# A change to a kernel

A Trainium2 kernel in raw Bass. Each change is traced through the code before it is run; then its result is given, and at the end why.

## The inputs

From the reference program:

~~~python
kernel_name = 'mk_hybrid_d1_jaxref_r8_083d00'
~~~

The reference program's inputs, by name, type and shape:

~~~text
L0_attn_a_x: float32 [32, 256, 128]
L0_attn_a_rel_pos: float32 [16, 256]
L0_attn_a_in_proj_w: float32 [384, 128]
L0_attn_a_in_proj_b: float32 [384]
L0_attn_a_out_w: float32 [128, 128]
L0_attn_a_out_b: float32 [128]
L0_attn_a_w1: float32 [512, 128]
L0_attn_a_b1: float32 [512]
L0_attn_a_w2: float32 [128, 512]
L0_attn_a_b2: float32 [128]
L0_attn_a_ln1_g: float32 [128]
L0_attn_a_ln1_b: float32 [128]
L0_attn_a_ln2_g: float32 [128]
L0_attn_a_ln2_b: float32 [128]
L0_attn_b_Wz: float32 [128, 128]
L0_attn_b_bz: float32 [128]
L0_attn_b_Wh: float32 [128, 128]
L0_attn_b_bh: float32 [128]
L0_attn_b_gamma: float32 [128]
L0_attn_b_beta: float32 [128]
L0_ffn_router_w: float32 [8, 128]
L0_ffn_gate_w: float32 [8, 128, 256]
L0_ffn_gate_b: float32 [8, 256]
L0_ffn_up_w: float32 [8, 128, 256]
L0_ffn_up_b: float32 [8, 256]
L0_ffn_down_w: float32 [8, 256, 128]
L0_ffn_down_b: float32 [8, 128]
~~~

## The kernel

This version passes the check below. Parts that the changes do not touch are left out, as marked.

~~~python
import concourse.bass as bass
from concourse import mybir
from contextlib import ExitStack, contextmanager
F32 = mybir.dt.float32
F32R = mybir.dt.float32r
BF16 = mybir.dt.bfloat16
F16 = mybir.dt.float16
I32 = mybir.dt.int32
U32 = mybir.dt.uint32
ALU = mybir.AluOpType
ACT = mybir.ActivationFunctionType
AXX = mybir.AxisListType.X
P = 128
# ... lines 14 to 28 left out
def moments(nc, ch, stats, mom):
    ch.mark(nc.vector.tensor_tensor(mom[:, 0, :], stats[:, :, 1], stats[:, :, 4], ALU.add))
    ch.mark(nc.vector.tensor_tensor(mom[:, 1, :], stats[:, :, 1], stats[:, :, 4], ALU.subtract))
    ch.step(nc.vector.tensor_tensor(mom[:, 2, :], stats[:, :, 2], stats[:, :, 5], ALU.add))
    ch.mark(nc.vector.tensor_scalar(mom[:, 0, :], mom[:, 0, :], 0.5, None, ALU.mult))
    ch.step(nc.vector.tensor_tensor(mom[:, 1, :], mom[:, 1, :], mom[:, 1, :], ALU.mult))
    ch.step(nc.vector.scalar_tensor_tensor(mom[:, 3, :], mom[:, 2, :], 4.0 / P, mom[:, 1, :], ALU.mult, ALU.add))
# ... lines 36 to 47 left out
        self.B, self.S, self.E = x.shape
# ... lines 49 to 62 left out
def build(nc, ins, out):
    s = Shapes(ins["L0_attn_a_x"], ins["L0_attn_a_rel_pos"], ins["L0_attn_a_w1"], ins["L0_ffn_gate_w"])
    assert s.E == P and s.QT == 2 and s.H == 16 and s.HD == 8 and s.NE == 8
    with ExitStack() as kept:
# ... lines 67 to 77 left out
        region = Region(kept.enter_context(nc.sbuf_tensor("region", [P, s.REGION], F32)),
                        kept.enter_context(nc.sbuf_tensor("region_r", [P, s.REGION_R], F32R)))
# ... lines 80 to 100 left out
class Dispatch:
    def __init__(self, nc, ctx, s, tag, w, share):
        self.nc, self.s, self.w, self.share, self.last = nc, s, w, share, 0
        def sb(name, shape, dt=F32):
            return ctx.enter_context(nc.sbuf_tensor(tag + name, shape, dt))
# ... lines 106 to 112 left out
        self.index_f, self.index = sb("d_index_f", [P, 2, 4]), sb("d_index", [P, 2, 2, 4], I32)
# ... lines 114 to 133 left out
    def members(self, ch):
        ch.wait(self.last)
        return self.nc.vector.tensor_tensor(self.member[:], self.hot[:, 0], self.hot[:, 1], ALU.add)
# ... lines 137 to 139 left out
    def shares(self, ch, ex):
        V, share, den, second = self.nc.vector, self.share, self.den, ex[:, :, 1]
        ch.step(V.reduce_sum(self.sums[:], ex, AXX))
        ch.step(V.tensor_scalar(den[:], self.sums[:], 1e-9, 1.0, ALU.mult, ALU.add))
        ch.step(V.tensor_tensor(den[:], den[:], second, ALU.add))
# ... lines 145 to 154 left out
    def add_base(self, ch, ranks):
        ch.wait(self.last)
        self.then(ch, self.nc.vector.tensor_tensor(self.pos[:], ranks[:, 0:4 * self.s.NE].rearrange("p (t e) -> p t e", e=self.s.NE),
                                                   self.per_expert(self.base[:]), ALU.add))
        ch.wait(self.last)
    def move_base(self, ranks):
        return self.nc.vector.tensor_tensor(self.base[:], self.base[:], ranks[:, 4 * self.s.NE:5 * self.s.NE], ALU.add)
# ... lines 162 to 175 left out
    def pick_places(self, ch, ring):
        ch.wait(self.last)
        return self.nc.vector.tensor_copy(self.index[:, ring], self.index_f[:])
def slot_tables(nc, ctx, s, tag, w):
    def sb(name, shape, dt=F32):
        return ctx.enter_context(nc.sbuf_tensor(tag + name, shape, dt))
# ... lines 182 to 189 left out
    def make(ch):
# ... lines 191 to 194 left out
        ch.step(V.tensor_scalar(tiles_i[:], count[:], float(s.Q - 1), None, ALU.add))
        ch.step(V.tensor_scalar(tiles_i[:], tiles_i[:], 8, None, ALU.arith_shift_right))
        ch.step(V.tensor_copy(tiles_f[:], tiles_i[:]))
        ch.step(V.tensor_tensor_scan(ends[:], unit[:], tiles_f[:], 0.0, ALU.mult, ALU.add))
# ... lines 199 to 203 left out
        ch.step(V.scalar_tensor_tensor(st_f[:], ex_f[:], float(s.CAP // s.Q), st_f[:], ALU.mult, ALU.add))
# ... lines 205 to 211 left out
        ch.step(V.scalar_tensor_tensor(ex_w[:, 0:ST // 4 - 1], ex_h[:, 1:ST // 4], float(NE ** 4), ex_h[:, 0:ST // 4 - 1],
                                       ALU.mult, ALU.add))
        return V.tensor_copy(w["expert"][:], ex_w[:])
    return make
def attention(nc, ctx, s, ins, xres, ident, identb, w, z, region, share, slots_dram, pads_dram):
    H, HD, FF, B = s.H, s.HD, s.FF, s.B
    LANE = 32
    PAIRS = H // 2
# ... lines 220 to 223 left out
    BK = 3 * P
    ON_PE = ()
    ON_DVE = tuple(j for j in range(PAIRS) if j not in ON_PE)
    def sb(name, shape, dt=F32):
        return ctx.enter_context(nc.sbuf_tensor(name, shape, dt))
    def sem(name):
        return ctx.enter_context(nc.semaphore(name))
# ... lines 231 to 242 left out
    assert len(ON_DVE) == PAIRS
    bias32 = part(2 * PAIRS * BK).rearrange("p (h q) -> p h q", q=BK)
    biashi = sb("biashi", [P, max(1, 2 * len(ON_PE)), BK], F32R)
    biaslo = sb("biaslo", [P, max(1, 2 * len(ON_PE)), BK], F32R)
# ... lines 247 to 252 left out
    def plain(j):
        return slice(2 * ON_DVE.index(j), 2 * ON_DVE.index(j) + 2)
    def parts(j):
        return slice(2 * ON_PE.index(j), 2 * ON_PE.index(j) + 2)
    x_dram = ins["L0_attn_a_x"].rearrange("b (t p) e -> p (b t) e", p=P)
    with ExitStack() as c2:
        def sb2(name, shape, dt=F32):
            return c2.enter_context(nc.sbuf_tensor(name, shape, dt))
        def sem2(name):
            return c2.enter_context(nc.semaphore(name))
# ... lines 263 to 296 left out
        with nc.Block() as block:
# ... lines 298 to 316 left out
            def _(act):
# ... lines 318 to 336 left out
                for j in range(PAIRS):
                    act.wait_ge(taken, 3 + j + 1)
                    if j in ON_DVE:
                        nc.scalar.copy(biasb[:, 2 * j:2 * j + 2, :], bias32[:, plain(j), 0:2 * P])
                        nc.scalar.copy(bias32[:, plain(j), 2 * P:BK], bias32[:, plain(j), 0:P])
                    else:
                        nc.scalar.copy(biasb[:, 2 * j:2 * j + 2, :], biashi[:, parts(j), 0:2 * P].bitcast(F32))
                        nc.scalar.copy(biashi[:, parts(j), 2 * P:BK], biashi[:, parts(j), 0:P].bitcast(F32))
                        nc.scalar.copy(biaslo[:, parts(j), 2 * P:BK], biaslo[:, parts(j), 0:P].bitcast(F32))
# ... lines 346 to 380 left out
            def _(dve):
# ... lines 382 to 397 left out
                        ch.mark(nc.vector.tensor_copy(wqkv[:, c * s.E + j:(c + 1) * s.E:4],
                                                      pw[0][:, c * s.E + 4 * HD * j:c * s.E + 4 * HD * (j + 1)]))
                ch.step(nc.vector.tensor_copy(wqkv[:, 2 * s.E:], pw[0][:, 2 * s.E:3 * s.E]))
                nc.vector.tensor_copy(wo[:], pw[0][:, 3 * s.E:4 * s.E]).then_inc(taken, 1)
                dve.wait_ge(full, 2)
                ch.step(nc.vector.tensor_copy(w1[:], pw[1][:]))
                nc.vector.tensor_copy(w2[:].rearrange("p c e -> p (c e)"), pw[2][:]).then_inc(taken, 1)
                dve.wait_ge(full, 3)
                ch.step(nc.vector.tensor_tensor(bvcol[:], pw[0][:, FF // P + 2:FF // P + 3], inbcol[:, 2:3], ALU.add))
                nc.vector.tensor_scalar(bvrows[:], ones[:], bvcol[:], None, ALU.mult).then_inc(taken, 1)
                ch.step(nc.vector.tensor_tensor(bqk[:], pw[0][:, FF // P:FF // P + 2], inbcol[:, 0:2], ALU.add))
                ch.step(nc.vector.tensor_scalar(bqk[:, 0:1], bqk[:, 0:1], HD ** -0.5, None, ALU.mult))
                ch.step(nc.vector.tensor_tensor(b1[:], pw[0][:, 0:FF // P], b1ld[:], ALU.add))
                ch.step(nc.vector.tensor_scalar(wqkv[:], wqkv[:], gcol[:, 0:1], None, ALU.mult))
                ch.step(nc.vector.tensor_scalar(wqkv[:, 0:s.E], wqkv[:, 0:s.E], HD ** -0.5, None, ALU.mult))
                ch.step(nc.vector.tensor_scalar(w1[:], w1[:], gcol[:, 2:3], None, ALU.mult))
                ch.step(nc.vector.tensor_copy(w1hi[:], w1[:]))
                nc.vector.tensor_tensor(w1lo[:], w1[:], w1hi[:].bitcast(F32), ALU.subtract)
                dve.wait_ge(full, 4)
                nc.vector.tensor_tensor(outb[:], outb[:], pw[3][:, 0:s.E], ALU.add)
                nc.vector.tensor_copy(w["router"][:], pw[3][:, s.E:s.E + s.NE])
                for j in range(PAIRS):
                    dve.wait_ge(full, 5 + j)
                    src = pw[1 + j % 2][:].rearrange("p (h q) -> p h q", h=2)
                    if j in ON_DVE:
                        nc.vector.tensor_copy(bias32[:, plain(j), 0:2 * P], src).then_inc(taken, 1)
                    else:
                        ch.step(nc.vector.tensor_copy(biashi[:, parts(j), 0:2 * P], src))
                        nc.vector.tensor_tensor(biaslo[:, parts(j), 0:2 * P], src, biashi[:, parts(j), 0:2 * P].bitcast(F32),
                                                ALU.subtract).then_inc(taken, 1)
            @block.tensor
            def _(pe):
                pe.wait_ge(loaded, 16 * (NLOADS + 1))
                pe.wait_ge(filled, 2)
                for c in range(4):
                    last = nc.tensor.transpose(pw[0][:, c * P:(c + 1) * P], wrow[:, c, :], ident[:])
                last.then_inc(full, 1)
                for c in range(4):
                    nc.tensor.transpose(pw[1][:, c * P:(c + 1) * P], wrow[:, 4 + c, :], ident[:])
                for c in range(4):
                    last = nc.tensor.transpose(pw[2][:, c * P:(c + 1) * P], w2row[:, c * P:(c + 1) * P], ident[:])
                last.then_inc(full, 1)
                pe.wait_ge(taken, 2)
                nc.tensor.transpose(pw[3][:, s.E:s.E + s.NE], rrow[:], ident[0:s.NE, 0:s.NE])
                for c in range(3):
                    nc.tensor.matmul(pw[0][:, FF // P + c:FF // P + c + 1], wqkv[:, c * s.E:(c + 1) * s.E], gcol[:, 1:2],
                                     start=True, stop=True)
                for c in range(FF // P):
                    last = nc.tensor.matmul(pw[0][:, c:c + 1], w1[:, c * P:(c + 1) * P], gcol[:, 3:4],
                                            start=True, stop=True)
                last.then_inc(full, 1)
                pe.wait_ge(taken, 3)
                nc.tensor.matmul(pw[3][:, 0:s.E], bvrows[:], wo[:], start=True, stop=True).then_inc(full, 1)
                pe.wait_ge(rel_tab, 16)
                for j in range(PAIRS):
                    if j >= 2:
                        pe.wait_ge(taken, 3 + j - 1)
                    nc.tensor.matmul(pw[1 + j % 2][:], anti[:],
                                     hank[:, 2 * j:2 * j + 2, :].rearrange("p h q -> p (h q)"),
                                     start=True, stop=True).then_inc(full, 1)
    xn = sb("xn", [P, 2, s.E])
    xnT = sb("xnT", [P, 2 * P])
    xlb = sb("xlb", [P, RING, 2, s.E])
    hi, lo = (part(4 * P, F32R).rearrange("p (c q) -> p c q", c=2) for _ in range(2))
    maxhi = sb("maxhi", [H, 2 * P], F32R)
    maxlo = sb("maxlo", [H, 2 * P], F32R)
    stats = sb("stats", [P, 2, 6])
    mv = sb("mv", [P, RING, 2, 2])
    arg = sb("arg", [P, 2, 2])
    rs = sb("rs", [P, RING, 2, 2])
    stats2 = sb("stats2", [P, 2, 6])
    mv2 = sb("mv2", [P, 2, 2])
    arg2 = sb("arg2", [P, 2])
    rs2 = sb("rs2", [P, 2])
    mx = sb("mx", [P, RING, H, 3])
    mq = sb("mq", [P, H])
    ebuf = sb("ebuf", [P, 2, 2, BK])
    exps = ebuf[:].rearrange("p n h q -> p (n h q)")[:, 0:8 * s.TILES].rearrange("p (t e) -> p t e", e=8)
    p32 = part(8 * BK).rearrange("p (n h q) -> p n h q", n=4, h=2)
    later = ExpertWeights(nc, ctx, s, ins, ident, w, region)
# ... lines 478 to 483 stand in the diff
    xb2 = sb("xb2", [P, 2, s.E])
    ysum = sb("ysum", [P, 2, s.E])
    xm = sb("xm", [P, 2, s.E])
    xmhi, xmlo = sb("xmhi", [P, 2 * P], F32R), sb("xmlo", [P, 2 * P], F32R)
    stats3, mv3, arg3, rs3 = sb("stats3", [P, 2, 6]), sb("mv3", [P, 2, 2]), sb("arg3", [P, 2]), sb("rs3", [P, 2])
    dT = sb("dT", [P, 2 * P])
    hT = sb("hT", [P, FF // P, 2 * P])
    score_banks = ctx.enter_context(nc.psum_tensor("score_banks", [P, 2, 512], F32))
    max_banks = ctx.enter_context(nc.psum_tensor("max_banks", [P, 2, 512], F32))
    bankTW = ctx.enter_context(nc.psum_tensor("bankTW", [P, 2, 512], F32))
    bankO = ctx.enter_context(nc.psum_tensor("bankO", [P, 2, 512], F32))
    def bankT(lo=0, hi=512):
        return bankTW[:, 0, lo:hi]
    def bankW(lo=0, hi=512):
        return bankTW[:, 1, lo:hi]
    T_full, T_free, W_full, W_free = sem("T_full"), sem("T_free"), sem("W_full"), sem("W_free")
    scores_full, scores_free = sem("scores_full"), sem("scores_free")
    maxed_full, maxed_free = sem("maxed_full"), sem("maxed_free")
    spread, max_spread = sem("spread"), sem("max_spread")
    hi_ready, lo_ready, maxhi_ready, max_ready = sem("hi_ready"), sem("lo_ready"), sem("maxhi_ready"), sem("max_ready")
    exped, weighed, O_taken = sem("exp_done"), sem("pv_done"), sem("O_taken")
    arg1_ready, rs1_ready, xn_ready, xlb_ready, xl_ready = (sem("arg1_ready"), sem("rs1_ready"), sem("xn_ready"),
                                                            sem("xlb_ready"), sem("xl_ready"))
    arg2_ready, rs2_ready = sem("arg2_ready"), sem("rs2_ready")
    xm_ready, ysum_ready = sem("xm_ready"), sem("ysum_ready")
    xm_high, arg3_ready, rs3_ready, d_normed = sem("xm_high"), sem("arg3_ready"), sem("rs3_ready"), sem("d_normed")
    d_compared, d_sorted, d_exped, d_chosen, d_placed, d_relabelled = (
        sem("d_compared"), sem("d_sorted"), sem("d_exped"), sem("d_chosen"), sem("d_placed"), sem("d_relabelled"))
    scattered = [[sem(f"d_scattered{k}_{g}") for g in range(2)] for k in range(2)]
    vchain, gchain = sem("attn_vector_steps"), sem("attn_gpsimd_steps")
    tabled, padded, z_loaded = sem("tables_made"), sem("rows_padded"), sem("z_loaded")
    FIRST, FULL = -3, 8
    T_USES = {"xmT": 2, "up": 2, "ot": 1, "row": 4, "oT": 1, "max": -1, "project": -3}
    W_USES = {"project": -2, "up": 2, "ot": 1, "router": 4, "norm": -3, "rank": 5, "att": 1, "down": 2}
    def exists(c):
        return 0 <= c < B
    def uses_of(order, b):
        return [u for u, at in order.items() if exists(b - at) and (u != "rank" or (b - at) % 2 == 1)]
    def use(order, name, c):
        b = c + order[name]
        return sum(len(uses_of(order, e)) for e in range(FIRST, b)) + uses_of(order, b).index(name)
    def useT(name, c):
        return use(T_USES, name, c)
    def useW(name, c):
        return use(W_USES, name, c)
    BODIES = range(FIRST, B + FULL)
    OFF_PE = tuple(j for j in range(PAIRS) if j not in ON_PE)
    def wait_exp(engine, c, j):
        if j in ON_PE:
            engine.wait_ge(scores_free, 8 * c + j + 1)
        else:
            engine.wait_ge(exped, len(OFF_PE) * c + OFF_PE.index(j) + 1)
    def half_of_ebuf(c, j):
        return (len(ON_DVE) * c + ON_DVE.index(j)) % 2
    def some(n):
        return n > 0
    def group(c):
        return c // 2 if exists(c) and c % 2 == 1 else None
    UPPER, LOWER = ((0, 1), (0, 2)), (2, 1)
    COPIES = 2 * 3 + 1
    def rows(h):
        return slice(LANE * (h % 4), LANE * (h % 4 + 1))
    def heads(t):
        return t.rearrange("p t (h d) -> p (t h) d", d=HD)
    def tiles(b):
        return xres[:, bass.ds(2 * b, 2), :]
    def tile(b, t):
        return xres[:, bass.ds(2 * b + t, 1), :].rearrange("p a e -> p (a e)")
    with nc.Block() as block:
        @block.tensor
        def _(pe):
            def takeT(name, c):
                n = useT(name, c)
                if some(n):
                    pe.wait_ge(T_free, n)
            def takeW(name, c):
                n = useW(name, c)
                if some(n):
                    pe.wait_ge(W_free, n)
            def norm_T(c):
# ... lines 564 to 592 left out
            def scores_for_max(c, n, j):
# ... lines 594 to 600 left out
                for hh in range(2):
                    h = 2 * j + hh
                    nc.tensor.matmul(r[:, hh, 0:P], biasb[:, h, P:2 * P], identb[:], start=True, stop=False,
                                     skip_group_check=True)
                    nc.tensor.matmul(r[:, hh, P:2 * P], biasb[:, h, 0:P], identb[:], start=False, stop=False,
                                     skip_group_check=True)
                    nc.tensor.matmul(r[:, hh, 2 * P:BK], biasb[:, h, 0:P], identb[:], start=False, stop=False,
                                     skip_group_check=True)
                for hh in range(2):
                    h = 2 * j + hh
                    nc.tensor.matmul(r[:, hh, 0:2 * P], qs[n][rows(h), h // 4, P:2 * P], ks[n][rows(h), h // 4, :],
                                     start=False, stop=True, skip_group_check=True)
                for hh in range(2):
                    h = 2 * j + hh
                    last = nc.tensor.matmul(r[:, hh, 2 * P:BK], qs[n][rows(h), h // 4, 0:P],
                                            ks[n][rows(h), h // 4, 0:P], start=False, stop=True, skip_group_check=True)
                last.then_inc(maxed_full, 1)
            def scores(c, n, j):
                if not exists(c):
                    return
                r = score_banks
                if j == 0:
                    pe.wait_ge(max_spread, 32 * (c + 1))
                if some(8 * c + j):
                    pe.wait_ge(scores_free, 8 * c + j)
                on_pe = j in ON_PE
                if on_pe:
                    for hh in range(2):
                        h = 2 * ON_PE.index(j) + hh
                        nc.tensor.matmul(r[:, hh, 0:BK], identr[:], biashi[:, h, :], start=True, stop=False,
                                         skip_group_check=True)
                        nc.tensor.matmul(r[:, hh, 0:BK], identr[:], biaslo[:, h, :], start=False, stop=False,
                                         skip_group_check=True)
                for hh in range(2):
                    h = 2 * j + hh
                    nc.tensor.matmul(r[:, hh, 0:2 * P], ks[n][rows(h), h // 4, 0:P], qs[n][rows(h), h // 4, :],
                                     start=not on_pe, stop=True, skip_group_check=on_pe)
                for hh in range(2):
                    h = 2 * j + hh
                    last = nc.tensor.matmul(r[:, hh, 2 * P:BK], ks[n][rows(h), h // 4, P:2 * P],
# ... lines 641 to 643 left out
            def weigh(c, n, g):
# ... lines 645 to 652 left out
                for kt in range(2):
                    for i in range(4):
                        h = 4 * g + i
                        out, cols = (lo, slice(0, 2 * P)) if kt == 0 else (lo + P, slice(2 * P, BK))
# ... lines 657 to 779 left out
                weigh(b, n, 1)
                router(b - 4)
                out_T(b - 1)
                scores(b, n, 6)
                scores_for_max(b + 2, before, 0)
                norm_T(b + 3)
                weigh(b, n, 2)
                rank(b - 5)
                max_T(b + 1, after)
                scores_for_max(b + 2, before, 1)
                scores(b, n, 7)
                out_proj(b - 1)
                project_q(b + 3)
                scores_for_max(b + 2, before, 2)
                mlp_down(b - 2, 0)
                mlp_down(b - 2, 1)
            for b in BODIES:
                body(b, b % RING)
            pe.wait_ge(scores_free, 8 * B)
            later.turn_biases(pe, score_banks[:, 0, :])
        @block.vector
        def _(dve):
            ch = Chain(dve, vchain)
            def norm_stats(c):
                if not exists(c):
                    return
                if some(c - RING + 1):
                    dve.wait_ge(xl_ready, c - RING + 1)
                    dve.wait_ge(xn_ready, c - RING + 1)
                for t in range(2):
                    ch.mark(nc.vector.bn_stats(stats[:, t, :], tile(c, t)))
                ch.wait(ch.base + ch.n)
            def norm_moments(c, n):
                if not exists(c):
                    return
                for t in range(2):
                    last = ch.mark(nc.vector.bn_aggr(mv[:, n, t, :], stats[:, t, :]))
                ch.wait(last)
                if some(c):
                    dve.wait_ge(rs1_ready, c)
                nc.vector.tensor_scalar(arg[:, 0, :], mv[:, n, :, 1], 1.0, EPS, ALU.mult, ALU.add)
                nc.vector.tensor_scalar(arg[:, 1, :], mv[:, n, :, 1], 1.0 + EPS, EPS * EPS, ALU.mult, ALU.add).then_inc(arg1_ready, 1)
            def take_q(c):
                if not exists(c):
                    return
                dve.wait_ge(hi_ready, 2 * c + 1)
                nc.vector.scalar_tensor_tensor(lo[:, 0, :], bankT(0, 2 * P), bqk[:, 0:1], hi[:, 0, :].bitcast(F32),
                                               ALU.add, ALU.subtract).then_inc(T_free, 1)
            def take_k(c):
                if not exists(c):
                    return
                dve.wait_ge(hi_ready, 2 * c + 2)
                nc.vector.scalar_tensor_tensor(lo[:, 1, :], bankW(0, 2 * P), bqk[:, 1:2], hi[:, 1, :].bitcast(F32),
                                               ALU.add, ALU.subtract).then_inc(W_free, 1)
            def reduce_max(c, n, j):
                if not exists(c):
                    return
                dve.wait_ge(maxed_full, 8 * c + j + 1)
                places = 4 * (2 * j % 4) + j // 2
                nc.vector.reduce_max(mx[:, n, places:places + 5:4, :],
                                     max_banks[:, :, 0:BK].rearrange("p h (k c) -> p h k c", k=3), AXX).then_inc(maxed_free, 1)
            def merge_max(c, n):
                if not exists(c):
                    return
                if some(c):
                    dve.wait_ge(maxhi_ready, c)
                dve.wait_ge(maxed_free, 8 * c + 8)
                nc.vector.tensor_tensor(mq[:], mx[:, n, :, 0], mx[:, n, :, 1], ALU.max).then_inc(max_ready, 1)
            def take_max(c):
                if not exists(c):
                    return
                dve.wait_ge(maxhi_ready, c + 1)
                nc.vector.scalar_tensor_tensor(maxlo[:], bankTW[0:H, 0, 0:2 * P], -1.0, maxhi[:].bitcast(F32),
                                               ALU.mult, ALU.subtract).then_inc(T_free, 1)
            def add_mask(c, j):
                if not exists(c) or j not in ON_DVE:
                    return
                dve.wait_ge(scores_full, 8 * c + j + 1)
                i = ON_DVE.index(j)
                if i >= 2:
# ... lines 860 to 867 stand in the diff
                dve.wait_ge(T_full, useT("ot", c) + 1)
                dve.wait_ge(W_full, useW("ot", c) + 1)
                turned = bankTW[:].rearrange("p t (h c) -> p (t h) c", c=VW)
                ch.step(nc.vector.reciprocal(rden[:], turned[:, :, HD:HD + 1]))
                for t, free in ((0, T_free), (1, W_free)):
                    nc.vector.tensor_tensor(onrm[:, t, :].rearrange("p (h d) -> p h d", d=HD), turned[:, t * H:(t + 1) * H, 0:HD],
                                            rden[:, t * H:(t + 1) * H, :].broadcast_to([P, H, HD]), ALU.mult).then_inc(free, 1)
            def second_norm(c, n):
                if not exists(c):
                    return
                dve.wait_ge(W_full, useW("att", c) + 1)
                dve.wait_ge(xlb_ready, c + 1)
                if some(c):
                    dve.wait_ge(ysum_ready, c)
                    dve.wait_ge(xm_ready, c)
                nc.vector.tensor_tensor(y1[:].rearrange("p t e -> p (t e)"), bankW(0, 2 * P),
                                        xlb[:, n, :, :].rearrange("p t e -> p (t e)"), ALU.add).then_inc(W_free, 1)
                dve.wait_ge(W_free, useW("att", c) + 1)
                for t in range(2):
                    last = ch.mark(nc.vector.bn_stats(stats2[:, t, :], y1[:, t, :]))
                ch.wait(last)
            def second_moments(c):
                if not exists(c):
                    return
                for t in range(2):
                    last = ch.mark(nc.vector.bn_aggr(mv2[:, t, :], stats2[:, t, :]))
                ch.wait(last)
                if some(c):
                    dve.wait_ge(rs2_ready, c)
                nc.vector.tensor_scalar(arg2[:], mv2[:, :, 1], 1.0, EPS, ALU.mult, ALU.add).then_inc(arg2_ready, 1)
            def finish(c):
                if not exists(c):
                    return
                dve.wait_ge(W_full, useW("down", c) + 1)
                dve.wait_ge(ysum_ready, c + 1)
                nc.vector.tensor_tensor(tiles(c).rearrange("p t e -> p (t e)"), bankW(0, 2 * P),
                                        ysum[:].rearrange("p t e -> p (t e)"), ALU.add).then_inc(W_free, 1)
            def take_low_xm(c):
                if not exists(c):
                    return
                dve.wait_ge(xm_high, c + 1)
                nc.vector.tensor_tensor(xmlo[:], bankT(0, 2 * P), xmhi[:].bitcast(F32), ALU.subtract).then_inc(T_free, 1)
            def row_stats(c):
                if not exists(c):
                    return
                dve.wait_ge(W_free, useW("down", c) + 1)
                if some(c):
                    dve.wait_ge(d_normed, c)
                for t in range(2):
                    ch.mark(nc.vector.bn_stats(stats3[:, t, :], tile(c, t)))
            def row_moments(c):
                if not exists(c):
                    return
                ch.wait(ch.base + ch.n)
                for t in range(2):
                    last = ch.mark(nc.vector.bn_aggr(mv3[:, t, :], stats3[:, t, :]))
                ch.wait(last)
                nc.vector.tensor_scalar(arg3[:], mv3[:, :, 1], 1.0, EPS, ALU.mult, ALU.add).then_inc(arg3_ready, 1)
            def sort(c):
                m = group(c)
                if m is None:
                    return
                dve.wait_ge(W_free, useW("router", c) + 1)
                d.sort(ch, m)
            def number(c):
                m = group(c)
                if m is not None:
                    d.number(ch, m).then_inc(d_compared, 1)
            def pick(c):
                m = group(c)
                if m is None:
                    return
                dve.wait_ge(d_compared, m + 1)
                d.pick(ch)
            def members(c):
                if group(c) is not None:
                    d.members(ch).then_inc(d_chosen, 1)
            def place_a(c):
                if group(c) is None:
                    return
# ... lines 948 to 1010 left out
            later.take_biases(dve, score_banks[:, 0, :])
# ... lines 1012 to 1018 left out
        def _(act):
# ... lines 1020 to 1049 left out
            def exponentials(c, j):
# ... lines 1051 to 1054 left out
                if j in ON_PE:
                    act.wait_ge(scores_full, 8 * c + j + 1)
                    nc.scalar.activation(p32[:, j % 4, :, :], score_banks[:, :, 0:BK], ACT.Exp).then_inc(scores_free, 1)
                else:
                    act.wait_ge(scores_free, 8 * c + j + 1)
                    nc.scalar.activation(p32[:, j % 4, :, :], ebuf[:, half_of_ebuf(c, j), :, :], ACT.Exp).then_inc(exped, 1)
# ... lines 1061 to 1187 left out
        def _(pool):
# ... lines 1189 to 1217 left out
            def normed(c, n):
# ... lines 1219 to 1221 left out
                for t in range(2):
                    last = nc.gpsimd.tensor_tensor(xlb[:, n, t, :], xlb[:, n, t, :], outb[:], ALU.add)
# ... lines 1224 to 1239 left out
            def biased_input(c):
# ... lines 1241 to 1244 left out
                for t in range(2):
                    last = ch.mark(nc.gpsimd.tensor_tensor(xb2[:, t, :], tile(c, t), b2[:], ALU.add))
                ch.wait(last)
            def residuals(c):
# ... lines 1249 to 1253 left out
                nc.gpsimd.tensor_tensor(ysum[:].rearrange("p t e -> p (t e)"), y1[:].rearrange("p t e -> p (t e)"),
                                        xb2[:].rearrange("p t e -> p (t e)"), ALU.add).then_inc(ysum_ready, 1)
            def row_root(c):
# ... lines 1257 to 1261 left out
                nc.gpsimd.tensor_tensor(rs3[:], arg3[:], neghalf[:, 0:2], ALU.pow).then_inc(rs3_ready, 1)
# ... lines 1263 to 1280 left out
            def scatter(c, k, t):
# ... lines 1282 to 1288 left out
                pool.indirect_dma_start(
                    slots_dram, bass.IndirectOffsetOnAxis(ap=d.index[:, m % 2, k, t:t + 1], axis=0),
# ... lines 1291 to 1314 left out
class ExpertWeights:
    def __init__(self, nc, ctx, s, ins, ident, w, region):
# ... lines 1317 to 1326 left out
        self.loaded, self.small, self.turned = (
            ctx.enter_context(nc.semaphore(n)) for n in ("experts_loaded", "biases_loaded", "biases_turned"))
# ... lines 1329 to 1358 left out
def run_dispatched(nc, s, tag, ident, w, slots_dram, choice_dram):
# ... lines 1360 to 1364 left out
    with phase(nc) as (ctx, new_sem):
        def sb(name, shape, dt=F32):
            return ctx.enter_context(nc.sbuf_tensor(tag + name, shape, dt))
        def sem(name):
            return new_sem(tag + name)
        def pb(name, n):
            return [ctx.enter_context(nc.psum_tensor(f"{tag}{name}{i}", [P, 512], F32)) for i in range(n)]
# ... lines 1372 to 1388 left out
        with nc.Block() as block:
# ... lines 1390 to 1473 left out
            def _(dve):
# ... lines 1475 to 1485 left out
                def hidden(i):
                    if i >= 4:
                        dve.wait_ge(y_full, i - 3)
                    for f in range(NF):
                        dve.wait_ge(silu_done, i * NF + f + 1)
                        nc.vector.scalar_tensor_tensor(hT[:, i % 4, f, :], bgu[i % 2 * NF + f][:, 2 * P:4 * P],
                                                       biases[:, i % 4, NF + f:NF + f + 1], act_[:, f, :], ALU.add, ALU.mult
                                                       ).then_inc(hid_done, 1)
                def take_y(i, e):
# ... lines 1495 to 1497 left out
                    nc.vector.tensor_tensor(yo[:, i % 4, :, :], by[i % 2][:, 0:2 * E].rearrange("p (t d) -> p t d", d=E),
                                            w["downb"][:, bass.ds(e, 1), :].broadcast_to([P, 2, E]), ALU.add).then_inc(y_done, 1)
# ... lines 1500 to 1523 left out
def combine(nc, s, xres, share, choice_dram, out):
# ... lines 1525 to 1527 left out
    with phase(nc) as (ctx, sem):
# ... lines 1529 to 1532 left out
        with nc.Block() as block:
# ... lines 1534 to 1546 left out
            def _(dve):
                with dve.Fori(0, CHUNKS // U) as it:
                    for q in range(U):
                        c = it * U + q
                        dve.wait_ge(loaded[q], it * 16 + 16)
                        for k in range(2):
                            if k == 1:
                                dve.wait_ge(half, c + 1)
                            for t in range(C):
                                x = xres[:, bass.ds(c * C + t, 1), :].rearrange("p a e -> p (a e)")
                                last = nc.vector.scalar_tensor_tensor(x, rows[:, q, t // 2, k, t % 2, :], share[:, k, bass.ds(c * C + t, 1)], x,
                                                                      ALU.mult, ALU.add)
# ... lines 1559 to 1565 left out
def recurrence(nc, s, ins, xres, ident, w, consts, shares, slots_dram, pads_dram, choice_dram):
    E, B, S, NE = s.E, s.B, s.S, s.NE
    share = shares[0]
    DEPTH = s.DEPTH
    with phase(nc) as (ctx, sem):
        def sb(name, shape, dt=F32):
            return ctx.enter_context(nc.sbuf_tensor(name, shape, dt))
# ... lines 1573 to 1635 left out
        with nc.Block() as block:
            @block.vector
            def _(dve):
                ch = Chain(dve, chain)
                def combine_rows(b, q):
                    dve.wait_ge(arrived[q], 16 * (b // 2 + 1))
                    for k in range(2):
                        for t in range(2):
                            if k == 1:
                                dve.wait_ge(first_added, b * 2 + t + 1)
                            nc.vector.scalar_tensor_tensor(
                                tile(b, t), rows[:, q, k, t, :], share[:, k, 2 * b + t:2 * b + t + 1], tile(b, t), ALU.mult, ALU.add
                            ).then_inc((first_added, added)[k], 1)
                def statistics(i, q):
# ... lines 1650 to 1668 left out
                    nc.vector.tensor_scalar(arg[:, q, :], mv[:, q, :, 1], 1.0, EPS, ALU.mult, ALU.add).then_inc(ready, 1)
# ... lines 1670 to 1673 left out
                def scan(b, q):
                    dve.wait_ge(gates, b + 1)
                    ch.step(nc.vector.scalar_tensor_tensor(relu[:, q, :], sg[:, q, :], 0.5, relu[:, q, :], ALU.min, ALU.add))
                    ch.step(nc.vector.tensor_tensor(val[:], z[:, q, :], relu[:, q, :], ALU.mult))
                    nc.vector.tensor_tensor_scan(hs[:, q, :], keep[:, q, :], val[:], 0.0, ALU.mult, ALU.add).then_inc(scanned, 1)
                def finish(b, q):
                    dve.wait_ge(out_normed, b + 1)
                    ch.step(nc.vector.tensor_tensor(flat(nh[:]), flat(zn[:, q, :, :]), flat(gamma[:]), ALU.mult))
                    last = nc.vector.tensor_tensor(tiles(b), flat(nh[:]), bh[q][:, 2 * P:4 * P], ALU.add)
# ... lines 1683 to 1727 left out
            def _(pool):
                ch = Chain(pool, gchain)
                pool.wait_ge(halves, 1)
                def scatter(m, k):
# ... lines 1732 to 1737 left out
                    for t in range(4):
                        pool.indirect_dma_start(
                            slots_dram, bass.IndirectOffsetOnAxis(ap=d.index[:, m % 2, k, t:t + 1], axis=0),
# ... lines 1741 to 1913 left out
    shape = inputs["L0_attn_a_x"].shape
# ... lines 1915 to 1918 left out
~~~

## The check

Each version is built for the chip and then run in the instruction-level simulator with its race detector on. The run must end, and the outputs must be finite and agree with the reference within bounds. A version can fail by a data race, a semaphore race, a deadlock, NaN or inf, wrong values, a read of memory that it has not written, or a refusal by the build. The simulator fills memory that was never written with NaN and refuses most reads of bytes that still belong to an earlier tile. The race detector takes semaphore waits and drains, with what follows from them, as order. Queue order serves between TensorE's matmuls and transposes, except in the row-tile case below; on another engine it does not order a compute instruction's write after an earlier compute instruction's read, whatever the distance. It also counts as data races, when nothing orders them, two engines on one PSUM bank and 32-partition quadrant, reads included; two matmuls from different row tiles of one tiling mode into one bank and quadrant; and two Pool instructions in which different Q7 cores both read or both write the same 16 partitions, the cores being counted from each operand's start partition. A wait on an engine's compute instruction covers its earlier compute instructions. Most reads of SBUF or PSUM bytes last written under another tensor's name are refused, padding included.

## Change 1, to the kernel above

~~~diff
--- before.py
+++ after.py
@@ -478,6 +478,7 @@
     tables = slot_tables(nc, ctx, s, "first_", w)
     outT = sb("outT", [P, 2, 512])
     rden = sb("rden", [P, 2 * H, 1])
+    acc = sb("acc", [P, 64])
     onrm = sb("onrm", [P, 2, s.E])
     oT = sb("oT", [P, 2 * P])
     y1 = sb("y1", [P, 2, s.E])
@@ -860,8 +861,8 @@
                     wait_exp(dve, c, ON_DVE[i - 2])
                 elif some(c):
                     wait_exp(dve, c - 1, ON_DVE[i - 2])
-                nc.vector.tensor_tensor(ebuf[:, half_of_ebuf(c, j), :, :], score_banks[:, :, 0:BK], bias32[:, plain(j), :],
-                                        ALU.add).then_inc(scores_free, 1)
+                [nc.vector.tensor_tensor_reduce(ebuf[:, half_of_ebuf(c, j), hh, :], score_banks[:, hh, 0:BK], bias32[:, 2 * ON_DVE.index(j) + hh, :], 1.0, -1.0e38,
+                                        ALU.add, ALU.max, acc[:, (16 * c + 2 * j + hh) % 64:(16 * c + 2 * j + hh) % 64 + 1]) for hh in range(2)][-1].then_inc(scores_free, 1)
             def normalise(c):
                 if not exists(c):
                     return
~~~

### Trace

1. The hunks.
- Hunk 1 adds the SBUF tensor `acc`, [128, 64] fp32, 256 bytes a partition.
- Hunk 2, in `add_mask`, replaces one `tensor_tensor` add by two `tensor_tensor_reduce` instructions, hh = 0 and 1. Each writes `ebuf[:, half, hh, :]`, reads `score_banks[:, hh, 0:BK]` and `bias32[:, 2*i+hh, :]`, takes 1.0, -1.0e38, add and max, and writes one column of `acc`. Only the second increments `scores_free`.

2. Space. Growth is 256 bytes; the region sizes are left out, so no total can be formed.

3. Operands. With BK = 384, the output is [128, 384] fp32 in SBUF, the first input [128, 384] inside bank hh of `score_banks`, the second [128, 384] in SBUF. The Trainium skill, "PSUM — Partial Sum Buffer", allows a VectorE instruction one tensor input from PSUM; there is exactly one. All operands start at partition 0. `plain(j)` was `slice(2*i, 2*i+2)`, so rows 2*i and 2*i+1 are the same bias rows; j = 7 gives 14 and 15 of 16. The Trainium skill does not say what `tensor_tensor_reduce` takes as arguments. Read by position, the output is (scores + bias) × 1.0, the old value, and `acc` gets a running max seeded with the immediate -1.0e38, a finite fp32 number.

4. Is `acc` read before it is written? The seed is an immediate, and the name `acc` occurs only as the last operand of the new instruction. No uninitialised byte of it is consumed under that reading.

5. Semaphore counts. `[-1].then_inc(scores_free, 1)` fires once per (c, j), as before. `scores` waits `scores_free >= 8*c+j`, `exponentials` waits `8*c+j+1`, and the tail waits `8 * B`; all are unchanged. Does the increment on hh = 1 cover hh = 0? The check states that a wait on an engine's compute instruction covers its earlier compute instructions, so TensorE's rewrite of bank 0 and ScalarE's read of `ebuf[:, half, 0, :]` both follow the first instruction.

6. Does the increment cover the accumulator write of hh = 1? The Trainium skill, "VectorE: DVE Perf Modes", describes an op with accumulator output as two instructions, the main one and an accumulator read. Where the builder attaches the increment is not printed. If it sits on the main part, the `acc` write of (c, j, 1) is covered by the next increment, from (c, j+1). The `ebuf` and PSUM accesses belong to the main part and are covered either way.

7. The pair against itself. hh = 0 and hh = 1 write different rows of `ebuf` (384 elements each), read different banks, and write adjacent, distinct columns of `acc`. Neither reads what the other writes, so no wait is needed between them.

8. Reuse of `acc` columns, (16c + 2j + hh) % 64. For c = 0: j = 0 gives 0 and 1, j = 7 gives 14 and 15. c = 1 gives 16 to 31, c = 3 gives 48 to 63, c = 4 returns to 0. The last c stays below 64 through the modulus. Is the write of (4, 0, 0) ordered after that of (0, 0, 0)? `add_mask(4, 0)` waits `scores_full >= 33`. That increment follows `scores(4, 0)`, which waited `scores_free >= 32`, the increment of `add_mask(3, 7)`. This covers every earlier VectorE instruction, including all writes of c = 0, even in the late case of step 6. In general (c, j) follows increment 8c+j, while the column's last writer produced increment 8(c-4)+j+1, which is 31 earlier. The `scores_full` increment lies in lines 641 to 643, left out and unchanged.

9. Reuse of `ebuf`. The half is (8c + j) % 2. (0,0) and (0,1) take halves 0 and 1 without an exp wait. (0,2) waits `exped >= 1`, the exp of (0,0), before rewriting half 0. (1,0) has i - 2 = -2, so `ON_DVE[-2]` = 6 and it waits `exped >= 7`; (1,1) waits 8. The waits stand before both new instructions, so each write follows ScalarE's read. The `exps` view aliases `ebuf`; its users are left out, and the bytes written under the name `ebuf` are the same 768 elements as before.

10. PSUM conflict. Both reads follow `scores_full >= 8c+j+1`; TensorE returns to `score_banks` only after `scores_free`. With `ON_PE` empty ScalarE does not read these banks in `exponentials`.

11. Weighing. The printed lines show no race, count mismatch or unwritten read. The riskiest new access is the rewrite of an `acc` column four trips later, closed by `pe.wait_ge(scores_free, 8 * c + j)` with `dve.wait_ge(scores_full, 8 * c + j + 1)`. The remaining doubt is the builder's acceptance of the instruction and its argument order, which the printed code does not settle. A pass is expected.

Verdict before the run: it passes the check (chance of passing: 66 in 100).

### Result

The version passed the check.

## Why change 1 passed

A near version failed with a data race:

~~~text
RaceCondition: Single-core race (core 0)
WRITE(arg3) without proper synchronization with prior op WRITE(arg3) which is DVE instruction #121, but this WRITE is only synchronized with DVE instructions through #118.
Prior Instruction I-8194 : DVE TENSOR_TENSOR_REDUCE_ADD_MAX wait:S[scores_full]>=1 out=[dt.float32@ebuf_set:[[1536, 128], [1, 384]], dt.float32@arg3_set:[[2, 128], [1, 1]]] in=[dt.float32@score_banks_set:[[1024, 128], [1, 384]], dt.float32@region_set:[[11264, 128], [1, 384]], -100000000000000000000000000000000000000, 1] isa_opcode=174 verify=True op_name=TENSOR_TENSOR_REDUCE_ADD_MAX rd1_en=True subdim=0 shape=CustomDveShape.TTSS imm2=0.0 row=1 perf_max=0 stateful=False 
[cut]
~~~

From that version to this one:

~~~diff
--- before.py
+++ after.py
@@ -479,4 +479,5 @@
     outT = sb("outT", [P, 2, 512])
     rden = sb("rden", [P, 2 * H, 1])
+    acc = sb("acc", [P, 64])
     onrm = sb("onrm", [P, 2, s.E])
     oT = sb("oT", [P, 2 * P])
@@ -862,5 +863,5 @@
                     wait_exp(dve, c - 1, ON_DVE[i - 2])
                 [nc.vector.tensor_tensor_reduce(ebuf[:, half_of_ebuf(c, j), hh, :], score_banks[:, hh, 0:BK], bias32[:, 2 * ON_DVE.index(j) + hh, :], 1.0, -1.0e38,
-                                        ALU.add, ALU.max, arg3[:, 0:1]) for hh in range(2)][-1].then_inc(scores_free, 1)
+                                        ALU.add, ALU.max, acc[:, (16 * c + 2 * j + hh) % 64:(16 * c + 2 * j + hh) % 64 + 1]) for hh in range(2)][-1].then_inc(scores_free, 1)
             def normalise(c):
                 if not exists(c):
~~~

The easiest place to break was the second output of `tensor_tensor_reduce`, the accumulator column. The rule comes from the message, read with the check's text: two DVE writes of the same bytes need a semaphore wait or an explicit drain to order them, and queue order does not supply that order.

The near version passed `arg3[:, 0:1]` for both hh. The message's prior instruction I-8194 carries `wait:S[scores_full]>=1`, so it is `add_mask(0, 0)` with hh = 0; its outputs are `ebuf` and one column of `arg3`. It is DVE instruction #121, and the later `WRITE(arg3)` is synchronized only through #118. The later writer is cut from the message; it is likely hh = 1 of the same pair, since no wait stands between the two.

The passing version writes column `(16 * c + 2 * j + hh) % 64` of `acc`, so the pair uses distinct columns, 0 and 1 on the first trip. A column returns after 64 / 16 = 4 values of c. By then `pe.wait_ge(scores_free, 8 * c + j)` and `dve.wait_ge(scores_full, 8 * c + j + 1)` order the write after the earlier one. The old single add had no accumulator output, so nothing collided there. No printed line reads `acc`. Behaviour on a chip: not run.

The trace in hindsight. The forecast was right. Steps 7 and 8 decided it: distinct `acc` columns within the pair, and reuse ordered through `scores_free` and `scores_full`. The doubt of steps 3 and 11 is settled: the build accepts the instruction and its argument order, and the near version's message lists the last operand among the outputs, with the seed and 1 among the inputs. Step 6's doubt over where the increment sits is not settled and did not matter. Step 3 guessed the argument meaning by position; step 8 rested on the left-out `scores_full` increment, step 9 on the left-out users of `exps`.

To carry over. When a VectorE instruction gains an accumulator output, treat that column as a write even if nothing reads it: check that back-to-back instructions use different columns and that a semaphore chain or an explicit drain orders each reuse.
